# A change to a kernel

A Trainium2 kernel in raw Bass. Each change is traced through the code before it is run; then its result is given, and at the end why.

## The inputs

The reference program's inputs, by name, type and shape:

~~~text
x: float32 [128, 128, 256]
adj: float32 [128, 128]
L0_gnn_b: float32 [128]
L1_gnn_w_qkv: float32 [256, 768]
L1_gnn_w_proj: float32 [256, 256]
L1_gnn_b_proj: float32 [256]
L1_gnn_ln_gamma: float32 [256]
L1_gnn_ln_beta: float32 [256]
~~~

## The kernel

This version passes the check below. Parts that the changes do not touch are left out, as marked.

~~~python
from contextlib import ExitStack
import numpy as np
import concourse.bass as bass
from concourse import mybir
B, N, D = 128, 128, 256
H, HD = 8, 32
G = 4
STEPS = B // G
P = 128
DC = D // P
HC = P // HD
UNITS = G * DC
WS = 16.0
MS = 32.0
MASKED = -1e30
SCALE = float(HD) ** -0.5 / (WS * WS)
EPS = 1e-5
SC_SLOTS = 4
ROW_TILES = 4
SLOTS = 3
SUM_SEL = 2.0 ** -8
ROW_SEL = 2.0 ** -8
OS = WS * ROW_SEL / SUM_SEL
PAIR = 2 * DC
ACT_CONST = 6
DVE_CONST = 18
def build(nc, x, adj, bias0, w_qkv, w_proj, b_proj, gamma, beta, out):
    F32, F16, BF16 = mybir.dt.float32, mybir.dt.float16, mybir.dt.bfloat16
    ALU, ACT, AX = mybir.AluOpType, mybir.ActivationFunctionType, mybir.AxisListType
    with ExitStack() as ctx:
        def sb(name, shape, dt=F32):
            return ctx.enter_context(nc.sbuf_tensor(name, shape, dt))
        def ps(name, shape, dt=F32):
            return ctx.enter_context(nc.psum_tensor(name, shape, dt))
        def sem(name):
            return ctx.enter_context(nc.semaphore(name))
        adj_sb = sb("adj_sb", [P, N])
        w_sb = sb("w_sb", [P, DC, 3 * D])
# ... lines 39 to 45 left out
        w_hi = sb("w_hi", [P, DC, 3 * D], F16)
        w_lo = sb("w_lo", [P, DC, 3 * D], F16)
        adjT_hi = sb("adjT_hi", [P, N], F16)
        adjT_lo = sb("adjT_lo", [P, N], F16)
        mask_n = sb("mask_n", [P, 2, N], BF16)
        ident_rep = sb("ident_rep", [P, ROW_TILES, ROW_TILES, HD], BF16)
# ... lines 52 to 54 left out
        bp_rows = sb("bp_rows", [P, D], F16)
        bias_ones = sb("bias_ones", [P, P], F16)
        identf = sb("identf", [P, P])
        identb = sb("identb", [P, P], BF16)
# ... lines 59 to 96 left out
        o_sb = sb("o_sb", [P, G, D])
# ... lines 98 to 104 left out
        sc_ps = [ps(f"sc_ps{i}", [P, HC, N]) for i in range(SC_SLOTS)]
        a_ps = [ps(f"a_ps{i}", [P, G * N]) for i in range(2)]
        sum_ps = ps("sum_ps", [P, 4, N])
        pv_ps = ps("pv_ps", [P, PAIR, N])
        o_ps = sum_ps[:, 2:4].rearrange("p c n -> p (c n)")
        core_load = sem("core_load")
        adj_load = sem("adj_load")
        c_load = sem("c_load")
        pool_const = sem("pool_const")
        act_const = sem("act_const")
        dve_const = sem("dve_const")
# ... lines 116 to 130 left out
        v_ready = sem("v_ready")
        qk_psum = sem("qk_psum")
# ... lines 133 to 151 left out
        o_psum = sem("o_psum")
        o_ready = sem("o_ready")
# ... lines 154 to 161 left out
        mask_psum = sem("mask_psum")
        mask_ready = sem("mask_ready")
# ... lines 164 to 166 left out
        def wait(eng, s, value):
            if value > 0:
                eng.wait_ge(s, value)
        def pipeline(step):
            for t in range(STEPS + 2):
                step(t, t % SLOTS, t < STEPS, 1 <= t <= STEPS, t >= 2, t + 1 < STEPS, t + 2 < STEPS, t + 3 < STEPS)
        block = ctx.enter_context(nc.Block())
        @block.sync
        def _(sp):
# ... lines 176 to 182 left out
            def copy_x(t):
                wait(sp, copied, 16 * t)
                nc.sync.dma_start(out.rearrange("(g b) n d -> g (b n) d", b=G)[t],
                                  x.rearrange("(g b) n d -> g (b n) d", b=G)[t]).then_inc(copied, 16)
            def load_x(t, par):
                wait(sp, h_ready, G * (t - 2))
                sp.wait_ge(x_loaded, 16 * t)
                nc.sync.dma_start(x_sb[:, par], xg[t]).then_inc(x_loaded, 16)
            def first_transposes():
                for part, ready in enumerate((hhi_ready, hlo_ready)):
                    sp.wait_ge(ready, G)
                    nc.sync.dma_start_transpose(hT[:, 0, part].rearrange("p b c n -> p (b c) n"),
                                                h_parts[:, 0, part].rearrange("p b d -> p (b d)")).then_inc(
                                                    hT_in if part else hT_first, 16)
            def transpose_h(t, par):
                wait(sp, v_psum, 2 * (t - 2))
                sp.wait_ge(hhi_ready, G * (t + 1))
                sp.wait_ge(hlo_ready, G * (t + 1))
                nc.sync.dma_start_transpose(hT[:, par].rearrange("p a b c n -> p (a b c) n"),
                                            h_parts[:, par].rearrange("p a b d -> p (a b d)")).then_inc(hT_in, 16)
            ORDER = ("C0 T0 X0").split()
            def step(t, k, a, e, d, prep, norm, load):
                for what in ORDER:
                    kind, i = what[0], int(what[1])
                    if kind == "C" and a:
                        copy_x(t)
                    elif kind == "T" and prep:
                        transpose_h(t + 1, (k + 1) % SLOTS)
                    elif kind == "X" and load:
                        load_x(t + 3, k)
            load_x(1, 1)
            first_transposes()
            load_x(2, 2)
            pipeline(step)
        @block.tensor
        def _(pe):
            pe.wait_ge(adj_load, 16)
            pe.wait_ge(pool_const, 1)
            nc.tensor.transpose(sc_ps[0][:, 0, :], adj_sb[:], identf[:]).then_inc(adjT_ps, 1)
            pe.wait_ge(act_const, 2)
            pe.wait_ge(dve_const, 3)
            def layer0(t, par, i):
                pe.wait_ge(qkhi_ready, 4 * t + 3 + i)
                pe.wait_ge(qklo_ready, 4 * t + 3 + i)
# ... lines 227 to 266 left out
            def mask_scores(t, j, e):
                if e:
                    pe.wait_ge(p_ready, UNITS * (t - 1) + HC * (j + 1))
                elif j == 1:
                    pe.wait_ge(smax_ready, HC)
                put_mask(mask_q)
            def scores(t, j):
                pe.wait_ge(qkhi_ready, 4 * t + 2 * j + 2)
                pe.wait_ge(qklo_ready, 4 * t + 2 * j + 2)
# ... lines 276 to 282 left out
            def transpose_max(t):
                pe.wait_ge(smax_twice, t + 1)
                nc.tensor.transpose(sc_ps[0][:, 0, :], smax[:].rearrange("p i s j b -> p (i s j b)"),
                                    identf[:]).then_inc(maxT_psum, 1)
            def mask_scores_T(g, j, a):
# ... lines 288 to 291 left out
                else:
                    pe.wait_ge(p_ready, UNITS * g + HC)
                put_mask(mask_k)
            def scores_T(g, j):
                for b in range(G):
                    for k, q in ((qk_hi, qk_hi), (qk_hi, qk_lo), (qk_lo, qk_hi)):
                        for i in range(HC):
                            head = slice(HD * i, HD * (i + 1))
# ... lines 300 to 306 left out
            def values(g, par, u):
# ... lines 308 to 311 left out
                if u == 0:
                    pe.wait_ge(p_ready, UNITS * (g + 1))
                    wait(pe, oT_ready, 2 * g)
                    wait(pe, rsum_ready, g)
                    wait(pe, o_ready, G * g)
                for i in range(HC):
                    h = HC * j + i
                    nc.tensor.matmul(pv_ps[HD * i:HD * (i + 1), u % PAIR], v_sb[:, par, b, HD * h:HD * (h + 1)],
# ... lines 320 to 324 left out
            def spread(g, i):
# ... lines 326 to 330 left out
                for n in range(PAIR):
                    mm = nc.tensor.matmul(pv_ps[:, n], sel_row[:, PAIR * i + n].rearrange("p h d -> p (h d)"), rpair[:],
                                          start=True, stop=True)
                mm.then_inc(r_psum, 1)
            def project_o(g, b):
                pe.wait_ge(ohi_ready, 2 * g + b // 2 + 1)
                pe.wait_ge(olo_ready, G * g + b + 1)
                wait(pe, o_ready, G * g + b)
                if b == 0:
                    pe.wait_ge(rsum_ready, g + 1)
                if g == 0 and b == 0:
                    pe.wait_ge(act_const, ACT_CONST)
                    pe.wait_ge(dve_const, DVE_CONST)
                nc.tensor.matmul(o_ps, bias_ones[:], bp_rows[:], start=True, stop=False)
                for k, (o, w) in enumerate(((oT_hi, wp_hi), (oT_hi, wp_lo), (oT_lo, wp_hi))):
                    for j in range(DC):
                        mm = nc.tensor.matmul(o_ps, o[:, b, j], w[:, j], start=False, stop=(k == 2 and j == DC - 1))
                mm.then_inc(o_psum, 1)
            ORDER = ("Q0 Y0 Y1 Y2 Y3 N0 E0 Q1 R0 Q2 K0 S0 R1 O0 Q3 O1 L0 N1 E1 O2 L1 O3 K1 S1 V0 V1 P0 P1 P2 P3 M0").split()
            def step(t, k, a, e, d, prep, norm, load):
                if t == 0:
                    pe.wait_ge(pool_const, 2)
                    pe.wait_ge(act_const, 3)
                    pe.wait_ge(dve_const, 5)
                    for way in range(2):
                        for c in range(ROW_TILES):
                            mm = nc.tensor.matmul(sc_ps[1 + way][:, c], ident_rep[:, c].rearrange("p r k -> p (r k)"),
                                                  mask_n[:, way], start=True, stop=True)
                        mm.then_inc(mask_psum, 1)
                    pe.wait_ge(mask_ready, 2)
                if t == 1:
                    pe.wait_ge(pool_const, 6)
                    pe.wait_ge(act_const, 4)
                for what in ORDER:
                    kind, i = what[0], int(what[1])
                    if kind == "L" and a:
                        layer0(t, k, i)
                    elif kind == "Q" and a:
                        project_qk(t, k, i)
                    elif kind == "V" and a:
                        project_v(t, k, i)
                    elif kind == "K" and a:
                        mask_scores(t, i, e)
                    elif kind == "S" and a:
                        scores(t, i)
                    elif kind == "M" and a:
                        transpose_max(t)
                    elif kind == "N" and e:
                        mask_scores_T(t - 1, i, a)
                    elif kind == "E" and e:
                        scores_T(t - 1, i)
                    elif kind == "P" and e:
                        values(t - 1, (k + 2) % SLOTS, i)
                    elif kind == "Y" and d:
                        values(t - 2, (k + 1) % SLOTS, PAIR + i)
                    elif kind == "R" and d:
                        spread(t - 2, i)
                    elif kind == "O" and d:
                        project_o(t - 2, i)
            pipeline(step)
        @block.scalar
        def _(act):
            def mask_constants():
                act.wait_ge(pool_const, 2)
                nc.scalar.activation(ident_rep[:], identb[:].rearrange("p (c k) -> p c k", k=HD).unsqueeze(2).to_broadcast(
                    [P, ROW_TILES, ROW_TILES, HD]), ACT.Copy).then_inc(act_const, 1)
            def row_constants():
                act.wait_ge(dve_const, 8)
                nc.scalar.activation(ms_sel[:], ms_rows[:].unsqueeze(2).to_broadcast([P, UNITS, N]), ACT.Copy,
                                     scale=MS / ROW_SEL).then_inc(act_const, 1)
            def later_constants():
                nc.scalar.activation(wp_hi[:], wp_sb[:], ACT.Copy, scale=WS).then_inc(act_const, 1)
                nc.scalar.activation(bp_parts[:, 0], bproj_sb[:], ACT.Copy).then_inc(act_const, 1)
            def rectify(t, par, b):
                if b == 0:
                    act.wait_ge(norm1, 4 * (t + 1))
                    wait(act, hlo_ready, G * t)
                nc.scalar.activation(h_sb[:, b], x_sb[:, par, b], ACT.Relu, bias=shift1[:, par, b:b + 1],
                                     scale=rstd1[:, par, b:b + 1]).then_inc(h_ready, 1)
            def h_high(t, par, b):
                act.wait_ge(h_ready, G * t + b + 1)
                if b == 0:
                    wait(act, a_psum, 2 * (t - 2))
                    wait(act, hT_in, 16 * (t - 2))
                nc.scalar.activation(h_parts[:, par, 0, b], h_sb[:, b], ACT.Copy).then_inc(hhi_ready, 1)
            def take_masks():
                for way, to in enumerate((mask_q, mask_k)):
                    act.wait_ge(mask_psum, way + 1)
                    nc.scalar.activation(to[:], sc_ps[1 + way][:], ACT.Copy).then_inc(mask_ready, 1)
            def layer0_numbers(t, par):
                act.wait_ge(amax_ready, 2 * (t + 1))
                wait(act, kept, t - 2)
                nc.scalar.activation(l0[:, par], amax[:], ACT.Relu, bias=bias0_sb[:, 0:1],
                                     scale=1.0 / WS).then_inc(l0_ready, 1)
            def take_v(t, par, i):
                act.wait_ge(v_psum, 2 * t + i + 1)
                nc.scalar.activation(v_sb[:, par, 2 * i:2 * i + 2].rearrange("p b d -> p (b d)"), a_ps[i][:],
                                     ACT.Copy).then_inc(v_ready, 1)
            def qk_high(t, c):
                act.wait_ge(qk_psum, 4 * t + c + 1)
                if c == 0:
                    wait(act, st_psum, DC * (t - 1))
                nc.scalar.activation(qk_hi[:, t % 2, c // 2, c % 2].rearrange("p b n -> p (b n)"), a_ps[c % 2][:],
                                     ACT.Copy).then_inc(qkhi_ready, 1)
            def max_high(t):
                act.wait_ge(maxT_psum, t + 1)
                wait(act, clo_ready, t)
                nc.scalar.activation(cpart[:], sc_ps[0][:, 0, :], ACT.Copy, scale=max_flag[:, 0:1]).then_inc(chi_ready, 1)
            def exps(g, u):
                j, i = u // HC, u % HC
                act.wait_ge(st_psum, DC * g + j + 1)
                if u == 0:
                    wait(act, pv_psum, UNITS * g)
                nc.scalar.activation(p_sb[:, j, i], sc_ps[i][:], ACT.Exp, scale=SCALE).then_inc(p_ready, 1)
            def take_pv(g, i):
                act.wait_ge(pv_psum, UNITS * g + PAIR * (i + 1))
                if i == 0:
                    wait(act, oT_ready, 2 * g)
                nc.scalar.activation(pv_sb[:, 2 * i:2 * i + 2].rearrange("p b c n -> p (b c) n"), pv_ps[:],
                                     ACT.Copy).then_inc(pv_ready, 1)
            def o_high(g, i):
                act.wait_ge(oT_ready, 2 * g + i + 1)
                if i == 0:
                    wait(act, o_psum, G * g)
                nc.scalar.activation(oT_hi[:, 2 * i:2 * i + 2], oT[:, 2 * i:2 * i + 2], ACT.Copy).then_inc(ohi_ready, 1)
            def take_o(g, b):
                act.wait_ge(o_psum, G * g + b + 1)
                if b == 0:
                    wait(act, tw_ready, G * g)
                nc.scalar.activation(o_sb[:, b], o_ps, ACT.Copy, scale=1.0 / (OS * WS)).then_inc(o_ready, 1)
            ORDER = ("Y0 Q0 E0 E1 E2 Q1 E3 C0 Q2 R0 R1 R2 O0 C1 R3 H0 Q3 H1 H2 H3 O1 E4 E5 O2 E6 E7 O3 V0 L0 A0 M0 V1").split()
            def step(t, k, a, e, d, prep, norm, load):
                if t == 1:
                    row_constants()
                    later_constants()
                for what in ORDER:
                    kind, i = what[0], int(what[1])
                    if kind == "L" and a:
                        layer0_numbers(t, k)
                    elif kind == "Q" and a:
                        qk_high(t, i)
                    elif kind == "V" and a:
                        take_v(t, k, i)
                    elif kind == "M" and a:
                        max_high(t)
                    elif kind == "E" and e:
                        exps(t - 1, i)
                    elif kind == "A" and e:
                        take_pv(t - 1, 0)
                    elif kind == "Y" and d:
                        take_pv(t - 2, 1)
                    elif kind == "O" and d:
                        take_o(t - 2, i)
                    elif kind == "C" and d:
                        o_high(t - 2, i)
                    elif kind == "R" and prep:
                        rectify(t + 1, (k + 1) % SLOTS, i)
                    elif kind == "H" and prep:
                        h_high(t + 1, (k + 1) % SLOTS, i)
            act.wait_ge(adjT_ps, 1)
            nc.scalar.activation(adjT_hi[:], sc_ps[0][:, 0, :], ACT.Copy, scale=WS).then_inc(act_const, 1)
            act.wait_ge(core_load, 16)
            nc.scalar.activation(w_hi[:], w_sb[:], ACT.Copy, scale=WS).then_inc(act_const, 1)
            for b in range(G):
                rectify(0, 0, b)
            for b in range(G):
                h_high(0, 0, b)
            mask_constants()
            take_masks()
            act.wait_ge(c_load, 16 * 5)
            pipeline(step)
        @block.vector
        def _(dve):
            nc.vector.memset(mhalf[:], -0.5).then_inc(dve_const, 1)
            def stats_x(t, par):
                dve.wait_ge(x_loaded, 16 * (t + 1))
                wait(dve, mv1_ready, G * t)
                for b in range(G):
                    nc.vector.bn_stats(st1[:, b], x_sb[:, par, b]).then_inc(stats1, 1)
            def aggregate_x(t):
                dve.wait_ge(stats1, G * (t + 1))
                wait(dve, norm1, 4 * t)
                for b in range(G):
                    nc.vector.bn_aggr(mv1[:, b], st1[:, b]).then_inc(mv1_ready, 1)
            def layer0_max(t, i):
                dve.wait_ge(a_psum, 2 * t + i + 1)
                if i == 0:
                    wait(dve, l0_ready, t)
                nc.vector.tensor_reduce(amax[:, 2 * i:2 * i + 2], a_ps[i][:].rearrange("p (b d) -> p b d", b=2), AX.X,
                                        ALU.max).then_inc(amax_ready, 1)
# ... lines 521 to 536 left out
            def repeat_max(t):
                dve.wait_ge(smax_ready, UNITS * (t + 1))
                nc.vector.tensor_copy(smax[:, :, 1], smax[:, :, 0]).then_inc(smax_twice, 1)
            def max_low(t):
                dve.wait_ge(chi_ready, t + 1)
                wait(dve, st_psum, DC * t)
                nc.vector.scalar_tensor_tensor(crow[:], sc_ps[0][:, 0, :], -1.0 / MS, cpart[:], ALU.mult,
                                               ALU.subtract).then_inc(clo_ready, 1)
# ... lines 545 to 565 left out
            def stats_o(g, b):
                dve.wait_ge(o_ready, G * g + b + 1)
                nc.vector.bn_stats(st2[:, b], o_sb[:, b]).then_inc(stats2, 1)
            def aggregate_o(g):
                dve.wait_ge(stats2, G * (g + 1))
                wait(dve, norm2, 4 * g)
                wait(dve, tw_ready, G * g)
                for b in range(G):
                    nc.vector.bn_aggr(mv2[:, b], st2[:, b]).then_inc(mv2_ready, 1)
            def finish(g, i):
                for b in (i // 2 * 2, i // 2 * 2 + 1):
# ... lines 577 to 582 left out
                    else:
# ... lines 584 to 586 left out
                        nc.vector.scalar_tensor_tensor(y_sb[:, b], t_sb[:, b], base2[:, b:b + 1], beta_sb[:],
                                                       ALU.add, ALU.add).then_inc(y_ready, 1)
            ORDER = ("I0 I1 Q0 I2 O0 Q1 Q2 O1 S0 S1 S2 S3 Q3 B0 X0 B1 B2 L0 B3 L1 G0 S4 S5 S6 S7 F0 U0 F1 F2 F3 X1 M0").split()
            def step(t, k, a, e, d, prep, norm, load):
                if t == 0:
                    row_constants()
                if t == 2:
                    later_constants()
                for what in ORDER:
                    kind, i = what[0], int(what[1])
                    if kind == "I" and d:
                        invert_sums(t - 2, i)
                    elif kind == "O" and d:
                        scale_o(t - 2, i)
                    elif kind == "B" and d:
                        stats_o(t - 2, i)
                    elif kind == "G" and d:
                        aggregate_o(t - 2)
                    elif kind == "F" and d:
                        finish(t - 2, i)
                    elif kind == "S" and a:
                        row_max(t, i)
                    elif kind == "U" and a:
                        repeat_max(t)
                    elif kind == "M" and a:
                        max_low(t)
                    elif kind == "L" and a:
                        layer0_max(t, i)
                    elif kind == "Q" and a:
                        qk_low(t, i)
                    elif kind == "X" and norm:
                        if i == 0:
                            stats_x(t + 2, (k + 2) % SLOTS)
                        else:
                            aggregate_x(t + 2)
            def split_core():
                dve.wait_ge(adjT_ps, 1)
                dve.wait_ge(act_const, 1)
                nc.vector.scalar_tensor_tensor(adjT_lo[:], sc_ps[0][:, 0, :], WS, adjT_hi[:], ALU.mult,
                                               ALU.subtract).then_inc(dve_const, 1)
                dve.wait_ge(core_load, 16)
                dve.wait_ge(act_const, 2)
                nc.vector.scalar_tensor_tensor(w_lo[:], w_sb[:], WS, w_hi[:], ALU.mult,
                                               ALU.subtract).then_inc(dve_const, 1)
            def mask_constants():
                nc.vector.tensor_scalar(mask_n[:, 0], adj_sb[:], 0.0, MASKED, ALU.is_equal, ALU.mult).then_inc(dve_const, 1)
                nc.vector.tensor_scalar(mask_n[:, 1], sc_ps[0][:, 0, :], 0.0, MASKED, ALU.is_equal,
                                        ALU.mult).then_inc(dve_const, 1)
            def row_constants():
                dve.wait_ge(pool_const, 6)
                nc.vector.tensor_reduce(lo_rows[:], lo_pick[:].rearrange("p h u -> p (h u)"), AX.X,
                                        ALU.add).then_inc(dve_const, 1)
                dve.wait_ge(dve_const, 6)
                nc.vector.tensor_scalar(max_flag[:], lo_rows[:], 1.0 / MS, 0.0, ALU.mult, ALU.add).then_inc(dve_const, 1)
                nc.vector.tensor_reduce(ms_rows[:], sel_row[:, :, :, 0], AX.X, ALU.add).then_inc(dve_const, 1)
            def later_constants():
                nc.vector.memset(bias_ones[:], OS * WS).then_inc(dve_const, 1)
                nc.vector.memset(bp_rows[:], 0.0).then_inc(dve_const, 1)
                dve.wait_ge(c_load, 16 * 5)
                dve.wait_ge(act_const, 5)
                nc.vector.scalar_tensor_tensor(wp_lo[:], wp_sb[:], WS, wp_hi[:], ALU.mult,
                                               ALU.subtract).then_inc(dve_const, 1)
                dve.wait_ge(act_const, 6)
                nc.vector.tensor_tensor(bproj_r1[:], bproj_sb[:], bp_parts[:, 0], ALU.subtract).then_inc(dve_const, 1)
                dve.wait_ge(dve_const, DVE_CONST - 6)
                nc.vector.tensor_copy(bp_parts[:, 1], bproj_r1[:]).then_inc(dve_const, 1)
                dve.wait_ge(dve_const, DVE_CONST - 5)
                nc.vector.tensor_tensor(bproj_r2[:], bproj_r1[:], bp_parts[:, 1], ALU.subtract).then_inc(dve_const, 1)
                dve.wait_ge(dve_const, DVE_CONST - 4)
                nc.vector.tensor_copy(bp_parts[:, 2], bproj_r2[:]).then_inc(dve_const, 1)
                dve.wait_ge(dve_const, DVE_CONST - 3)
                for i in range(3):
                    nc.vector.tensor_copy(bp_rows[HD * i:HD * i + 1], bp_parts[HD * i:HD * i + 1, i]).then_inc(dve_const, 1)
            stats_x(0, 0)
            aggregate_x(0)
            split_core()
            mask_constants()
            stats_x(1, 1)
            aggregate_x(1)
            pipeline(step)
        @block.gpsimd
        def _(pool):
            for i, m in enumerate((identf, identb)):
# ... lines 670 to 689 left out
            def o_low(g, b):
                pool.wait_ge(ohi_ready, 2 * g + b // 2 + 1)
                if b == 0:
                    wait(pool, o_psum, G * g)
                nc.gpsimd.tensor_tensor(oT_lo[:, b], oT[:, b], oT_hi[:, b], ALU.subtract).then_inc(olo_ready, 1)
# ... lines 695 to 704 left out
            def keep_l0(g, par):
                pool.wait_ge(l0_ready, g + 1)
                wait(pool, norm2, 4 * g)
                nc.gpsimd.tensor_scalar(l0_kept[:], l0[:, par], 1.0, 0.0, ALU.mult, ALU.add).then_inc(kept, 1)
            def widen(g, b):
                if b == 0:
                    pool.wait_ge(norm2, 4 * (g + 1))
                nc.gpsimd.tensor_scalar(w2_sb[:, b], gamma_sb[:], rstd2[:, b:b + 1], 1.0,
                                        ALU.mult, ALU.add).then_inc(w2_ready, 1)
            def store(g):
                pool.wait_ge(copied, 16 * (g + 1))
                pool.wait_ge(y_ready, G * (g + 1))
                nc.gpsimd.dma_start(og[g], y_sb[:], accum_op=ALU.add).then_inc(stored, 16)
            def later_constants():
# ... lines 719 to 726 left out
                for part in range(2):
                    nc.gpsimd.affine_select(out=sel_row[:], in_=sel_row[:], compare_op=ALU.not_equal, fill=ROW_SEL,
                                            base=-UNITS * part, pattern=[[-1, UNITS], [-HD, HC], [0, HD]],
                                            channel_multiplier=1).then_inc(pool_const, 1)
                    pool.wait_ge(pool_const, 4 + part)
                nc.gpsimd.affine_select(out=lo_pick[:], in_=lo_pick[:], compare_op=ALU.not_equal, fill=-1.0, base=-UNITS,
                                        pattern=[[-HD, HC], [-1, UNITS]], channel_multiplier=1).then_inc(pool_const, 1)
            ORDER = ("C0 C1 C2 C3 H0 H1 H2 H3 N0 W0 W1 W2 K0 W3 D0 X0").split()
            def step(t, k, a, e, d, prep, norm, load):
                if t == 1:
                    pool.wait_ge(c_load, 16 * 5)
                for what in ORDER:
                    kind, i = what[0], int(what[1])
                    if kind == "C" and d:
                        o_low(t - 2, i)
                    elif kind == "X" and norm:
                        invert_std_x(t + 2, (k + 2) % SLOTS)
                    elif kind == "H" and prep:
                        h_low(t + 1, (k + 1) % SLOTS, i)
                    elif kind == "N" and d:
                        normalise_o(t - 2)
                    elif kind == "K" and e:
                        keep_l0(t - 1, (k + 2) % SLOTS)
                    elif kind == "W" and d:
                        widen(t - 2, i)
                    elif kind == "D" and d:
                        store(t - 2)
            pool.wait_ge(dve_const, 1)
            invert_std_x(0, 0)
            for b in range(G):
                h_low(0, 0, b)
            invert_std_x(1, 1)
            later_constants()
            pipeline(step)
            pool.wait_ge(stored, 16 * STEPS)
_INS = ["x", "adj", "L0_gnn_b", "L1_gnn_w_qkv", "L1_gnn_w_proj", "L1_gnn_b_proj", "L1_gnn_ln_gamma", "L1_gnn_ln_beta"]
def kernel(**inputs):
# ... lines 764 to 767 left out
    for name in _INS:
        a = np.ascontiguousarray(inputs[name])
        arrays[f"in_{name}"] = a
        args.append(nc.dram_tensor(f"in_{name}", a.shape, mybir.dt.from_np(a.dtype), kind="ExternalInput").ap())
    out = nc.dram_tensor("out", (B, N, D), mybir.dt.float32, kind="ExternalOutput").ap()
# ... lines 773 to 776 left out
~~~

## The check

Each version is built for the chip and then run in the instruction-level simulator with its race detector on. The run must end, and the outputs must be finite and agree with the reference within bounds. A version can fail by a data race, a semaphore race, a deadlock, NaN or inf, wrong values, a read of memory that it has not written, or a refusal by the build. The simulator fills memory that was never written with NaN and refuses most reads of bytes that still belong to an earlier tile.

## Change 1, to the kernel above

~~~diff
--- before.py
+++ after.py
@@ -22,8 +22,9 @@
 ROW_SEL = 2.0 ** -8
 OS = WS * ROW_SEL / SUM_SEL
 PAIR = 2 * DC
-ACT_CONST = 6
-DVE_CONST = 18
+AWAKE = 26
+ACT_CONST = 5
+DVE_CONST = 19
 def build(nc, x, adj, bias0, w_qkv, w_proj, b_proj, gamma, beta, out):
     F32, F16, BF16 = mybir.dt.float32, mybir.dt.float16, mybir.dt.bfloat16
     ALU, ACT, AX = mybir.AluOpType, mybir.ActivationFunctionType, mybir.AxisListType
@@ -106,7 +107,8 @@
         a_ps = [ps(f"a_ps{i}", [P, G * N]) for i in range(2)]
         sum_ps = ps("sum_ps", [P, 4, N])
         pv_ps = ps("pv_ps", [P, PAIR, N])
-        o_ps = sum_ps[:, 2:4].rearrange("p c n -> p (c n)")
+        def o_ps(g, b):
+            return a_ps[b % 2][:, D:] if g == STEPS - 1 else sum_ps[:, 2:4].rearrange("p c n -> p (c n)")
         core_load = sem("core_load")
         adj_load = sem("adj_load")
         c_load = sem("c_load")
@@ -167,9 +169,15 @@
         def wait(eng, s, value):
             if value > 0:
                 eng.wait_ge(s, value)
-        def pipeline(step):
-            for t in range(STEPS + 2):
-                step(t, t % SLOTS, t < STEPS, 1 <= t <= STEPS, t >= 2, t + 1 < STEPS, t + 2 < STEPS, t + 3 < STEPS)
+        def phases(t):
+            return t % SLOTS, t < STEPS, 1 <= t <= STEPS, 2 <= t < STEPS + 2, t + 1 < STEPS, t + 2 < STEPS, t + 3 < STEPS
+        def pipeline(step, first, order, last):
+            for t in range(STEPS):
+                for what in (first if t == 0 else order):
+                    step(t, what[0], int(what[1]), *phases(t))
+            for what in last:
+                t = STEPS + len(what) - 2
+                step(t, what[0], int(what[1]), *phases(t))
         block = ctx.enter_context(nc.Block())
         @block.sync
         def _(sp):
@@ -195,32 +203,44 @@
                                                 h_parts[:, 0, part].rearrange("p b d -> p (b d)")).then_inc(
                                                     hT_in if part else hT_first, 16)
             def transpose_h(t, par):
+                if t == 1:
+                    sp.wait_ge(qk_psum, 1)
                 wait(sp, v_psum, 2 * (t - 2))
                 sp.wait_ge(hhi_ready, G * (t + 1))
                 sp.wait_ge(hlo_ready, G * (t + 1))
                 nc.sync.dma_start_transpose(hT[:, par].rearrange("p a b c n -> p (a b c) n"),
                                             h_parts[:, par].rearrange("p a b d -> p (a b d)")).then_inc(hT_in, 16)
             ORDER = ("C0 T0 X0").split()
-            def step(t, k, a, e, d, prep, norm, load):
-                for what in ORDER:
-                    kind, i = what[0], int(what[1])
-                    if kind == "C" and a:
-                        copy_x(t)
-                    elif kind == "T" and prep:
-                        transpose_h(t + 1, (k + 1) % SLOTS)
-                    elif kind == "X" and load:
-                        load_x(t + 3, k)
+            FIRST = ("T0 X0 C0").split()
+            LAST = ()
+            def step(t, kind, i, k, a, e, d, prep, norm, load):
+                if kind == "C" and a:
+                    copy_x(t)
+                elif kind == "T" and prep:
+                    transpose_h(t + 1, (k + 1) % SLOTS)
+                elif kind == "X" and load:
+                    load_x(t + 3, k)
             load_x(1, 1)
             first_transposes()
             load_x(2, 2)
-            pipeline(step)
+            pipeline(step, FIRST, ORDER, LAST)
         @block.tensor
         def _(pe):
             pe.wait_ge(adj_load, 16)
             pe.wait_ge(pool_const, 1)
             nc.tensor.transpose(sc_ps[0][:, 0, :], adj_sb[:], identf[:]).then_inc(adjT_ps, 1)
+            pe.wait_ge(pool_const, 2)
             pe.wait_ge(act_const, 2)
-            pe.wait_ge(dve_const, 3)
+            pe.wait_ge(dve_const, 4)
+            for way in range(2):
+                for c in range(ROW_TILES):
+                    mm = nc.tensor.matmul(sc_ps[1 + way][:, c], ident_rep[:, c].rearrange("p r k -> p (r k)"),
+                                          mask_n[:, way], start=True, stop=True)
+                mm.then_inc(mask_psum, 1)
+            for _ in range(AWAKE):
+                nc.tensor.matmul(sc_ps[3][:], identb[:], identb[:].unsqueeze(1).to_broadcast([P, HC, P]),
+                                 start=True, stop=True)
+            pe.wait_ge(dve_const, 6)
             def layer0(t, par, i):
                 pe.wait_ge(qkhi_ready, 4 * t + 3 + i)
                 pe.wait_ge(qklo_ready, 4 * t + 3 + i)
@@ -269,6 +289,8 @@
                     pe.wait_ge(p_ready, UNITS * (t - 1) + HC * (j + 1))
                 elif j == 1:
                     pe.wait_ge(smax_ready, HC)
+                else:
+                    pe.wait_ge(mask_ready, 2)
                 put_mask(mask_q)
             def scores(t, j):
                 pe.wait_ge(qkhi_ready, 4 * t + 2 * j + 2)
@@ -293,6 +315,9 @@
                     pe.wait_ge(p_ready, UNITS * g + HC)
                 put_mask(mask_k)
             def scores_T(g, j):
+                if g == 0 and j == 0:
+                    pe.wait_ge(pool_const, 6)
+                    pe.wait_ge(act_const, 3)
                 for b in range(G):
                     for k, q in ((qk_hi, qk_hi), (qk_hi, qk_lo), (qk_lo, qk_hi)):
                         for i in range(HC):
@@ -313,7 +338,6 @@
                     pe.wait_ge(p_ready, UNITS * (g + 1))
                     wait(pe, oT_ready, 2 * g)
                     wait(pe, rsum_ready, g)
-                    wait(pe, o_ready, G * g)
                 for i in range(HC):
                     h = HC * j + i
                     nc.tensor.matmul(pv_ps[HD * i:HD * (i + 1), u % PAIR], v_sb[:, par, b, HD * h:HD * (h + 1)],
@@ -335,59 +359,52 @@
             def project_o(g, b):
                 pe.wait_ge(ohi_ready, 2 * g + b // 2 + 1)
                 pe.wait_ge(olo_ready, G * g + b + 1)
-                wait(pe, o_ready, G * g + b)
+                if g < STEPS - 1:
+                    wait(pe, o_ready, G * g + b)
+                elif b < 2:
+                    pe.wait_ge(v_ready, 2 * STEPS)
+                else:
+                    pe.wait_ge(o_ready, G * g + b - 1)
                 if b == 0:
                     pe.wait_ge(rsum_ready, g + 1)
                 if g == 0 and b == 0:
                     pe.wait_ge(act_const, ACT_CONST)
                     pe.wait_ge(dve_const, DVE_CONST)
-                nc.tensor.matmul(o_ps, bias_ones[:], bp_rows[:], start=True, stop=False)
+                nc.tensor.matmul(o_ps(g, b), bias_ones[:], bp_rows[:], start=True, stop=False)
                 for k, (o, w) in enumerate(((oT_hi, wp_hi), (oT_hi, wp_lo), (oT_lo, wp_hi))):
                     for j in range(DC):
-                        mm = nc.tensor.matmul(o_ps, o[:, b, j], w[:, j], start=False, stop=(k == 2 and j == DC - 1))
+                        mm = nc.tensor.matmul(o_ps(g, b), o[:, b, j], w[:, j], start=False, stop=(k == 2 and j == DC - 1))
                 mm.then_inc(o_psum, 1)
             ORDER = ("Q0 Y0 Y1 Y2 Y3 N0 E0 Q1 R0 Q2 K0 S0 R1 O0 Q3 O1 L0 N1 E1 O2 L1 O3 K1 S1 V0 V1 P0 P1 P2 P3 M0").split()
-            def step(t, k, a, e, d, prep, norm, load):
-                if t == 0:
-                    pe.wait_ge(pool_const, 2)
-                    pe.wait_ge(act_const, 3)
-                    pe.wait_ge(dve_const, 5)
-                    for way in range(2):
-                        for c in range(ROW_TILES):
-                            mm = nc.tensor.matmul(sc_ps[1 + way][:, c], ident_rep[:, c].rearrange("p r k -> p (r k)"),
-                                                  mask_n[:, way], start=True, stop=True)
-                        mm.then_inc(mask_psum, 1)
-                    pe.wait_ge(mask_ready, 2)
-                if t == 1:
-                    pe.wait_ge(pool_const, 6)
-                    pe.wait_ge(act_const, 4)
-                for what in ORDER:
-                    kind, i = what[0], int(what[1])
-                    if kind == "L" and a:
-                        layer0(t, k, i)
-                    elif kind == "Q" and a:
-                        project_qk(t, k, i)
-                    elif kind == "V" and a:
-                        project_v(t, k, i)
-                    elif kind == "K" and a:
-                        mask_scores(t, i, e)
-                    elif kind == "S" and a:
-                        scores(t, i)
-                    elif kind == "M" and a:
-                        transpose_max(t)
-                    elif kind == "N" and e:
-                        mask_scores_T(t - 1, i, a)
-                    elif kind == "E" and e:
-                        scores_T(t - 1, i)
-                    elif kind == "P" and e:
-                        values(t - 1, (k + 2) % SLOTS, i)
-                    elif kind == "Y" and d:
-                        values(t - 2, (k + 1) % SLOTS, PAIR + i)
-                    elif kind == "R" and d:
-                        spread(t - 2, i)
-                    elif kind == "O" and d:
-                        project_o(t - 2, i)
-            pipeline(step)
+            FIRST = ("Q0 Q1 Q2 K0 S0 Q3 L0 L1 K1 S1 V0 V1 M0").split()
+            LAST = ("N0 E0 Y0 Y1 Y2 Y3 N1 E1 R0 R1 O0 O1 P0 P1 P2 P3 O2 O3 Y0+ Y1+ Y2+ Y3+ R0+ R1+ O0+ O1+ O2+ "
+                    "O3+").split()
+            def step(t, kind, i, k, a, e, d, prep, norm, load):
+                if kind == "L" and a:
+                    layer0(t, k, i)
+                elif kind == "Q" and a:
+                    project_qk(t, k, i)
+                elif kind == "V" and a:
+                    project_v(t, k, i)
+                elif kind == "K" and a:
+                    mask_scores(t, i, e)
+                elif kind == "S" and a:
+                    scores(t, i)
+                elif kind == "M" and a:
+                    transpose_max(t)
+                elif kind == "N" and e:
+                    mask_scores_T(t - 1, i, a)
+                elif kind == "E" and e:
+                    scores_T(t - 1, i)
+                elif kind == "P" and e:
+                    values(t - 1, (k + 2) % SLOTS, i)
+                elif kind == "Y" and d:
+                    values(t - 2, (k + 1) % SLOTS, PAIR + i)
+                elif kind == "R" and d:
+                    spread(t - 2, i)
+                elif kind == "O" and d:
+                    project_o(t - 2, i)
+            pipeline(step, FIRST, ORDER, LAST)
         @block.scalar
         def _(act):
             def mask_constants():
@@ -395,7 +412,7 @@
                 nc.scalar.activation(ident_rep[:], identb[:].rearrange("p (c k) -> p c k", k=HD).unsqueeze(2).to_broadcast(
                     [P, ROW_TILES, ROW_TILES, HD]), ACT.Copy).then_inc(act_const, 1)
             def row_constants():
-                act.wait_ge(dve_const, 8)
+                act.wait_ge(dve_const, 9)
                 nc.scalar.activation(ms_sel[:], ms_rows[:].unsqueeze(2).to_broadcast([P, UNITS, N]), ACT.Copy,
                                      scale=MS / ROW_SEL).then_inc(act_const, 1)
             def later_constants():
@@ -419,6 +436,8 @@
                     nc.scalar.activation(to[:], sc_ps[1 + way][:], ACT.Copy).then_inc(mask_ready, 1)
             def layer0_numbers(t, par):
                 act.wait_ge(amax_ready, 2 * (t + 1))
+                if t == 0:
+                    act.wait_ge(c_load, 16 * 5)
                 wait(act, kept, t - 2)
                 nc.scalar.activation(l0[:, par], amax[:], ACT.Relu, bias=bias0_sb[:, 0:1],
                                      scale=1.0 / WS).then_inc(l0_ready, 1)
@@ -457,48 +476,47 @@
                 act.wait_ge(o_psum, G * g + b + 1)
                 if b == 0:
                     wait(act, tw_ready, G * g)
-                nc.scalar.activation(o_sb[:, b], o_ps, ACT.Copy, scale=1.0 / (OS * WS)).then_inc(o_ready, 1)
+                nc.scalar.activation(o_sb[:, b], o_ps(g, b), ACT.Copy, scale=1.0 / (OS * WS)).then_inc(o_ready, 1)
             ORDER = ("Y0 Q0 E0 E1 E2 Q1 E3 C0 Q2 R0 R1 R2 O0 C1 R3 H0 Q3 H1 H2 H3 O1 E4 E5 O2 E6 E7 O3 V0 L0 A0 M0 V1").split()
-            def step(t, k, a, e, d, prep, norm, load):
-                if t == 1:
+            FIRST = ("R0 R1 H0 R2 H1 R3 H2 H3 Q0 Q1 Q2 Q3 V0 M0 L0 V1 Z0 Z1").split()
+            LAST = ("E0 E1 E2 E3 Y0 E4 E5 E6 E7 C0 C1 O0 O1 A0 O2 O3 Y0+ C0+ C1+ O0+ O1+ O2+ O3+").split()
+            def step(t, kind, i, k, a, e, d, prep, norm, load):
+                if kind == "L" and a:
+                    layer0_numbers(t, k)
+                elif kind == "Q" and a:
+                    qk_high(t, i)
+                elif kind == "V" and a:
+                    take_v(t, k, i)
+                elif kind == "M" and a:
+                    max_high(t)
+                elif kind == "E" and e:
+                    exps(t - 1, i)
+                elif kind == "A" and e:
+                    take_pv(t - 1, 0)
+                elif kind == "Y" and d:
+                    take_pv(t - 2, 1)
+                elif kind == "O" and d:
+                    take_o(t - 2, i)
+                elif kind == "C" and d:
+                    o_high(t - 2, i)
+                elif kind == "R" and prep:
+                    rectify(t + 1, (k + 1) % SLOTS, i)
+                elif kind == "H" and prep:
+                    h_high(t + 1, (k + 1) % SLOTS, i)
+                elif kind == "Z" and i == 0:
                     row_constants()
+                elif kind == "Z":
                     later_constants()
-                for what in ORDER:
-                    kind, i = what[0], int(what[1])
-                    if kind == "L" and a:
-                        layer0_numbers(t, k)
-                    elif kind == "Q" and a:
-                        qk_high(t, i)
-                    elif kind == "V" and a:
-                        take_v(t, k, i)
-                    elif kind == "M" and a:
-                        max_high(t)
-                    elif kind == "E" and e:
-                        exps(t - 1, i)
-                    elif kind == "A" and e:
-                        take_pv(t - 1, 0)
-                    elif kind == "Y" and d:
-                        take_pv(t - 2, 1)
-                    elif kind == "O" and d:
-                        take_o(t - 2, i)
-                    elif kind == "C" and d:
-                        o_high(t - 2, i)
-                    elif kind == "R" and prep:
-                        rectify(t + 1, (k + 1) % SLOTS, i)
-                    elif kind == "H" and prep:
-                        h_high(t + 1, (k + 1) % SLOTS, i)
             act.wait_ge(adjT_ps, 1)
             nc.scalar.activation(adjT_hi[:], sc_ps[0][:, 0, :], ACT.Copy, scale=WS).then_inc(act_const, 1)
-            act.wait_ge(core_load, 16)
-            nc.scalar.activation(w_hi[:], w_sb[:], ACT.Copy, scale=WS).then_inc(act_const, 1)
+            mask_constants()
             for b in range(G):
                 rectify(0, 0, b)
-            for b in range(G):
-                h_high(0, 0, b)
-            mask_constants()
+                if b > 0:
+                    h_high(0, 0, b - 1)
+            h_high(0, 0, G - 1)
             take_masks()
-            act.wait_ge(c_load, 16 * 5)
-            pipeline(step)
+            pipeline(step, FIRST, ORDER, LAST)
         @block.vector
         def _(dve):
             nc.vector.memset(mhalf[:], -0.5).then_inc(dve_const, 1)
@@ -587,66 +605,68 @@
                         nc.vector.scalar_tensor_tensor(y_sb[:, b], t_sb[:, b], base2[:, b:b + 1], beta_sb[:],
                                                        ALU.add, ALU.add).then_inc(y_ready, 1)
             ORDER = ("I0 I1 Q0 I2 O0 Q1 Q2 O1 S0 S1 S2 S3 Q3 B0 X0 B1 B2 L0 B3 L1 G0 S4 S5 S6 S7 F0 U0 F1 F2 F3 X1 M0").split()
-            def step(t, k, a, e, d, prep, norm, load):
-                if t == 0:
+            FIRST = ("Q0 Q1 Q2 S0 S1 Q3 S2 S3 L0 Z0 S4 S5 S6 S7 U0 L1 M0 X0 X1 Z1").split()
+            LAST = ("I0 I1 I2 O0 O1 B0 B1 B2 B3 G0 I0+ I1+ I2+ O0+ O1+ F0 F1 F2 F3 B0+ B1+ B2+ B3+ G0+ F0+ F1+ "
+                    "F2+ F3+").split()
+            def step(t, kind, i, k, a, e, d, prep, norm, load):
+                if kind == "I" and d:
+                    invert_sums(t - 2, i)
+                elif kind == "O" and d:
+                    scale_o(t - 2, i)
+                elif kind == "B" and d:
+                    stats_o(t - 2, i)
+                elif kind == "G" and d:
+                    aggregate_o(t - 2)
+                elif kind == "F" and d:
+                    finish(t - 2, i)
+                elif kind == "S" and a:
+                    row_max(t, i)
+                elif kind == "U" and a:
+                    repeat_max(t)
+                elif kind == "M" and a:
+                    max_low(t)
+                elif kind == "L" and a:
+                    layer0_max(t, i)
+                elif kind == "Q" and a:
+                    qk_low(t, i)
+                elif kind == "X" and norm:
+                    if i == 0:
+                        stats_x(t + 2, (k + 2) % SLOTS)
+                    else:
+                        aggregate_x(t + 2)
+                elif kind == "Z" and i == 0:
                     row_constants()
-                if t == 2:
+                elif kind == "Z":
                     later_constants()
-                for what in ORDER:
-                    kind, i = what[0], int(what[1])
-                    if kind == "I" and d:
-                        invert_sums(t - 2, i)
-                    elif kind == "O" and d:
-                        scale_o(t - 2, i)
-                    elif kind == "B" and d:
-                        stats_o(t - 2, i)
-                    elif kind == "G" and d:
-                        aggregate_o(t - 2)
-                    elif kind == "F" and d:
-                        finish(t - 2, i)
-                    elif kind == "S" and a:
-                        row_max(t, i)
-                    elif kind == "U" and a:
-                        repeat_max(t)
-                    elif kind == "M" and a:
-                        max_low(t)
-                    elif kind == "L" and a:
-                        layer0_max(t, i)
-                    elif kind == "Q" and a:
-                        qk_low(t, i)
-                    elif kind == "X" and norm:
-                        if i == 0:
-                            stats_x(t + 2, (k + 2) % SLOTS)
-                        else:
-                            aggregate_x(t + 2)
-            def split_core():
+            def mask_constants():
                 dve.wait_ge(adjT_ps, 1)
                 dve.wait_ge(act_const, 1)
                 nc.vector.scalar_tensor_tensor(adjT_lo[:], sc_ps[0][:, 0, :], WS, adjT_hi[:], ALU.mult,
                                                ALU.subtract).then_inc(dve_const, 1)
-                dve.wait_ge(core_load, 16)
-                dve.wait_ge(act_const, 2)
-                nc.vector.scalar_tensor_tensor(w_lo[:], w_sb[:], WS, w_hi[:], ALU.mult,
-                                               ALU.subtract).then_inc(dve_const, 1)
-            def mask_constants():
                 nc.vector.tensor_scalar(mask_n[:, 0], adj_sb[:], 0.0, MASKED, ALU.is_equal, ALU.mult).then_inc(dve_const, 1)
                 nc.vector.tensor_scalar(mask_n[:, 1], sc_ps[0][:, 0, :], 0.0, MASKED, ALU.is_equal,
                                         ALU.mult).then_inc(dve_const, 1)
+            def split_core():
+                dve.wait_ge(core_load, 16)
+                nc.vector.tensor_scalar(w_hi[:], w_sb[:], WS, 0.0, ALU.mult, ALU.add).then_inc(dve_const, 1)
+                dve.wait_ge(dve_const, 5)
+                nc.vector.scalar_tensor_tensor(w_lo[:], w_sb[:], WS, w_hi[:], ALU.mult,
+                                               ALU.subtract).then_inc(dve_const, 1)
             def row_constants():
                 dve.wait_ge(pool_const, 6)
                 nc.vector.tensor_reduce(lo_rows[:], lo_pick[:].rearrange("p h u -> p (h u)"), AX.X,
                                         ALU.add).then_inc(dve_const, 1)
-                dve.wait_ge(dve_const, 6)
+                dve.wait_ge(dve_const, 7)
                 nc.vector.tensor_scalar(max_flag[:], lo_rows[:], 1.0 / MS, 0.0, ALU.mult, ALU.add).then_inc(dve_const, 1)
                 nc.vector.tensor_reduce(ms_rows[:], sel_row[:, :, :, 0], AX.X, ALU.add).then_inc(dve_const, 1)
             def later_constants():
                 nc.vector.memset(bias_ones[:], OS * WS).then_inc(dve_const, 1)
                 nc.vector.memset(bp_rows[:], 0.0).then_inc(dve_const, 1)
                 dve.wait_ge(c_load, 16 * 5)
-                dve.wait_ge(act_const, 5)
+                dve.wait_ge(act_const, 4)
                 nc.vector.scalar_tensor_tensor(wp_lo[:], wp_sb[:], WS, wp_hi[:], ALU.mult,
                                                ALU.subtract).then_inc(dve_const, 1)
-                dve.wait_ge(act_const, 6)
+                dve.wait_ge(act_const, 5)
                 nc.vector.tensor_tensor(bproj_r1[:], bproj_sb[:], bp_parts[:, 0], ALU.subtract).then_inc(dve_const, 1)
                 dve.wait_ge(dve_const, DVE_CONST - 6)
                 nc.vector.tensor_copy(bp_parts[:, 1], bproj_r1[:]).then_inc(dve_const, 1)
@@ -659,11 +679,11 @@
                     nc.vector.tensor_copy(bp_rows[HD * i:HD * i + 1], bp_parts[HD * i:HD * i + 1, i]).then_inc(dve_const, 1)
             stats_x(0, 0)
             aggregate_x(0)
+            mask_constants()
             split_core()
-            mask_constants()
             stats_x(1, 1)
             aggregate_x(1)
-            pipeline(step)
+            pipeline(step, FIRST, ORDER, LAST)
         @block.gpsimd
         def _(pool):
             for i, m in enumerate((identf, identb)):
@@ -709,6 +729,8 @@
             def widen(g, b):
                 if b == 0:
                     pool.wait_ge(norm2, 4 * (g + 1))
+                if g == 0 and b == 0:
+                    pool.wait_ge(c_load, 16 * 5)
                 nc.gpsimd.tensor_scalar(w2_sb[:, b], gamma_sb[:], rstd2[:, b:b + 1], 1.0,
                                         ALU.mult, ALU.add).then_inc(w2_ready, 1)
             def store(g):
@@ -732,32 +754,31 @@
                 nc.gpsimd.affine_select(out=lo_pick[:], in_=lo_pick[:], compare_op=ALU.not_equal, fill=-1.0, base=-UNITS,
                                         pattern=[[-HD, HC], [-1, UNITS]], channel_multiplier=1).then_inc(pool_const, 1)
             ORDER = ("C0 C1 C2 C3 H0 H1 H2 H3 N0 W0 W1 W2 K0 W3 D0 X0").split()
-            def step(t, k, a, e, d, prep, norm, load):
-                if t == 1:
-                    pool.wait_ge(c_load, 16 * 5)
-                for what in ORDER:
-                    kind, i = what[0], int(what[1])
-                    if kind == "C" and d:
-                        o_low(t - 2, i)
-                    elif kind == "X" and norm:
-                        invert_std_x(t + 2, (k + 2) % SLOTS)
-                    elif kind == "H" and prep:
-                        h_low(t + 1, (k + 1) % SLOTS, i)
-                    elif kind == "N" and d:
-                        normalise_o(t - 2)
-                    elif kind == "K" and e:
-                        keep_l0(t - 1, (k + 2) % SLOTS)
-                    elif kind == "W" and d:
-                        widen(t - 2, i)
-                    elif kind == "D" and d:
-                        store(t - 2)
+            FIRST = ("H0 H1 H2 H3 Z0 X0 ").split()
+            LAST = ("C0 C1 C2 C3 N0 W0 W1 W2 W3 K0 D0 C0+ C1+ C2+ C3+ N0+ W0+ W1+ W2+ W3+ D0+").split()
+            def step(t, kind, i, k, a, e, d, prep, norm, load):
+                if kind == "C" and d:
+                    o_low(t - 2, i)
+                elif kind == "X" and norm:
+                    invert_std_x(t + 2, (k + 2) % SLOTS)
+                elif kind == "H" and prep:
+                    h_low(t + 1, (k + 1) % SLOTS, i)
+                elif kind == "Z":
+                    later_constants()
+                elif kind == "N" and d:
+                    normalise_o(t - 2)
+                elif kind == "K" and e:
+                    keep_l0(t - 1, (k + 2) % SLOTS)
+                elif kind == "W" and d:
+                    widen(t - 2, i)
+                elif kind == "D" and d:
+                    store(t - 2)
             pool.wait_ge(dve_const, 1)
             invert_std_x(0, 0)
             for b in range(G):
                 h_low(0, 0, b)
             invert_std_x(1, 1)
-            later_constants()
-            pipeline(step)
+            pipeline(step, FIRST, ORDER, LAST)
             pool.wait_ge(stored, 16 * STEPS)
 _INS = ["x", "adj", "L0_gnn_b", "L1_gnn_w_qkv", "L1_gnn_w_proj", "L1_gnn_b_proj", "L1_gnn_ln_gamma", "L1_gnn_ln_beta"]
 def kernel(**inputs):
~~~

### Trace

1. Hunks in order.
- Constants: `AWAKE = 26`, `ACT_CONST` 6 to 5, `DVE_CONST` 18 to 19.
- `o_ps` becomes a function: `a_ps[b % 2][:, D:]` for g = 31, `sum_ps[:, 2:4]` otherwise.
- `pipeline` takes `first`, `order`, `last`; a trailing "+" means t = STEPS + 1.
- Sync: `qk_psum` wait in `transpose_h(1)`; FIRST is T0 X0 C0.
- Tensor: mask matmuls into `sc_ps[1]`, `sc_ps[2]` move up; 26 dummy matmuls go to `sc_ps[3]`; waits on `mask_ready`, `pool_const`, `act_const` move; `wait(pe, o_ready, G * g)` leaves `values`; `project_o` waits change; FIRST and LAST are new.
- Scalar: `w_hi` leaves; `c_load` wait moves to `layer0_numbers`; constants become Z0, Z1; new FIRST and LAST.
- Vector: `w_hi` arrives in `split_core`; `mask_constants` comes first; constants renumbered; new FIRST and LAST.
- Pool: `c_load` wait moves to `widen`; `later_constants` becomes Z0; new FIRST and LAST.

2. Do the constant counts agree? Scalar: `adjT_hi` 1, `ident_rep` 2, `ms_sel` 3, `wp_hi` 4, `bp_parts` 5. That matches `ACT_CONST`, the vector waits for 4 and 5, and the wait for 3 in `scores_T`. Vector: memset 1, `adjT_lo` 2, `mask_n` 3 and 4, `w_hi` 5, `w_lo` 6, `lo_rows` 7, `max_flag` 8, `ms_rows` 9, `bias_ones` 10, `bp_rows` 11, `wp_lo` 12, `bproj_r1` 13, `bp_parts[:, 1]` 14, `bproj_r2` 15, `bp_parts[:, 2]` 16, three copies 19. `DVE_CONST - 6` is 13, after `bproj_r1`. All counts agree.

3. Are the early mask matmuls and dummies safe? They wait for `pool_const` 2 (`identb`), `act_const` 2 (`ident_rep`) and `dve_const` 4 (both halves of `mask_n`). The dummies multiply bf16 by bf16, 4 × 128 = 512 columns, one bank, in `sc_ps[3]`; scalar then reads only `sc_ps[1]` and `sc_ps[2]`. The first `put_mask` now has `pe.wait_ge(mask_ready, 2)`. `sc_ps[0]` is read by scalar, then by vector behind `act_const` 1, and PE continues to projections only after `dve_const` 6.

4. Can `hT_in >= 16` be met by the wrong transpose? Scalar now runs R0 (t=1) before Q0, so `hlo_ready` 8 may arrive early. `if t == 1: sp.wait_ge(qk_psum, 1)` keeps the second increment behind the first projection, whose own waits are in left-out lines. With that order the old increment is consumed first.

5. Does FIRST lock up? Scalar R0 needs `norm1` 8: pool's `invert_std_x(1, 1)` precedes its pipeline, and vector's `aggregate_x(1)` precedes its own. Sync T0 needs `hlo_ready` 8, from pool H3, which depends on scalar H3 (or earlier), ahead of scalar Q0. PE Q0 needs only the first transposes. Vector Z0 waits for `pool_const` 6, from pool Z0 after H3. No cycle shows.

6. Do the `c_load` moves leave an unguarded read? `layer0_numbers(0)` waits before `bias0_sb`; Z1 on scalar follows L0; vector Z1 waits itself. `widen(0, 0)` waits before `gamma_sb`. `normalise_o` is partly left out.

7. New `o_ps` for g = 31: `project_o(31, 0)` and `(31, 1)` wait `v_ready` 64, so scalar has finished with both `a_ps` banks. b = 2 waits `o_ready` 125, that is `take_o(31, 0)`; b = 3 waits 126. The alternating banks hold.

8. What did the wait removed from `values` do? `sum_ps` is [128, 4, 128] fp32, 4 × 128 × 4 = 2048 bytes: exactly one bank, and for g < 31 `o_ps` is its upper half. `values` at u = 0 waits `rsum_ready`, which marks the sums as consumed, and `project_o` at b = 0 waits `rsum_ready, g + 1`. So `values` evidently writes sums into that bank; the exact line is left out. The removed wait held those writes until all four `take_o(g - 1, b)` had read `o_ps`.

9. Middle trip, t = 10: PE does O3 (g=8), K1, S1, V0, V1, then P0 (g=9). Is `take_o(8, 3)` finished? K1 waits `p_ready` 80, which is E7, and scalar's O3 comes after E7, so that wait does not cover it. Vector runs B3 (waiting `o_ready` 36) before L1, and L1 reads `a_ps[1]`, which V1 overwrites. V1's wait on `amax_ready` is in left-out lines, but that reuse requires one. So the steady state is plausibly ordered through vector.

10. Last trips. PE LAST reads `... R0 R1 O0 O1 P0 P1 P2 P3 O2 O3 Y0+ ...` at t = 32. O0 and O1 are `project_o(30, 0)` and `(30, 1)`; since 30 is not STEPS - 1 they write `sum_ps[:, 2:4]`. P0 is `values(31, u=0)` directly behind O1. The visible waits of P0:
- `p_ready` 256: scalar E7, and scalar LAST has `E4 E5 E6 E7 C0 C1 O0 O1 A0`, so E7 precedes O0 and O1.
- `oT_ready` 62: `scale_o(30)`, already required by scalar C1, ahead of O0.
- `rsum_ready` 31: already required by `project_o(30, 0)`.

None implies `take_o(30, 1)`, that is `o_ready` 122. `project_o(30, 1)` itself waited only for 121.

11. Is there another path? No V or L runs at t = 32, so the chain of step 9 is gone. Vector B1 waits for `take_o(30, 1)`, but PE waits on nothing after B1 before P0. When `project_o(30, 1)` raises `o_psum` to 122, scalar begins reading the upper half of the bank over all 128 partitions while PE proceeds to sums in the lower half. The Trainium skill's PSUM page says two engines on one bank and quadrant at once collide even at disjoint columns, with no arbitration. Nothing orders this pair.

12. A second consequence: O2 and O3 of g = 30 follow P3 with `start=True` over the whole bank, before Y0+ adds units 4 to 7. The same page says a first matmul clears the written bits of the whole bank in the quadrants it touches. If the sums of group 31 accumulate across u, as `sel_row`'s per-unit rows suggest, Y0+ would overwrite the sums of units 0 to 3, giving zeros to invert. The accumulation flags are left out, so this stays secondary.

13. Remaining LAST orders: scalar A0 needs `pv_psum` from P3, ahead of O2 on PE, so no lock. Vector F0 and F2 for g = 30 after O1+ need pool N0 and W0 to W3, which depend on G0, already passed; scalar O0+ then gets `tw_ready` 124. No cycle.

14. Weighing: the unordered P0 writes against `take_o(30, 1)` come first, on every schedule the waits allow; the cleared bits would corrupt group 31 afterwards. The forecast is a PSUM bank conflict between TensorE and ScalarE in the tail. The remaining doubt is the unseen sum matmul in `values`.

Verdict before the run: it fails with a data race (chance of passing: 12 in 100).

### Result

The version failed with a data race.

~~~text
PsumBankConflict: PSUM bank conflict (core 0): Activation READ(sum_ps) and the earlier PE WRITE(sum_ps) both use PSUM bank 6, partitions 0-31, and nothing orders them: the earlier instruction is PE instruction #14102 and engine Activation is only synchronized with PE instructions through #14097.
Prior Instruction I-15865 :  PE Matmult out=[dt.float32@sum_ps_set:[[512, 32], [1, 128]]] in=[dt.float32@p_sb_set:[[4096, 128], [1, 128]], dt.float32@sel_sum_set:[[256, 128], [1, 32]]] start_tensor_calc=True stop_tensor_calc=False tile_size=(128, 32) tile_position=(0, 0) 
Current Instruction I-18245 : ACT Activation wait:S[o_psum]>=122 out=[dt.float32@o_sb_set+256:[[1024, 128], [1, 256]]] in=[dt.float32@sum_ps_set+256:[[512, 128], [1, 256]], 0, 0.00390625, 0] func=ActivationFunctionType.Copy  update:S[o_ready]++1
~~~

## Trying a fix

Steps 10 and 11 found this. PE instruction #14102, a sum matmul of `values(31, 0)`, writes bank 6; Activation, waiting `o_psum` 122, is `take_o(30, 1)`, synchronized only through #14097. P0 needs `o_ready` 124, so O2 and O3 must precede it, and A0 must follow scalar's O3.

~~~diff
--- before.py
+++ after.py
@@ -339,4 +339,5 @@
                     wait(pe, oT_ready, 2 * g)
                     wait(pe, rsum_ready, g)
+                    wait(pe, o_ready, G * g)
                 for i in range(HC):
                     h = HC * j + i
@@ -378,5 +379,5 @@
             ORDER = ("Q0 Y0 Y1 Y2 Y3 N0 E0 Q1 R0 Q2 K0 S0 R1 O0 Q3 O1 L0 N1 E1 O2 L1 O3 K1 S1 V0 V1 P0 P1 P2 P3 M0").split()
             FIRST = ("Q0 Q1 Q2 K0 S0 Q3 L0 L1 K1 S1 V0 V1 M0").split()
-            LAST = ("N0 E0 Y0 Y1 Y2 Y3 N1 E1 R0 R1 O0 O1 P0 P1 P2 P3 O2 O3 Y0+ Y1+ Y2+ Y3+ R0+ R1+ O0+ O1+ O2+ "
+            LAST = ("N0 E0 Y0 Y1 Y2 Y3 N1 E1 R0 R1 O0 O1 O2 O3 P0 P1 P2 P3 Y0+ Y1+ Y2+ Y3+ R0+ R1+ O0+ O1+ O2+ "
                     "O3+").split()
             def step(t, kind, i, k, a, e, d, prep, norm, load):
@@ -480,5 +481,5 @@
             ORDER = ("Y0 Q0 E0 E1 E2 Q1 E3 C0 Q2 R0 R1 R2 O0 C1 R3 H0 Q3 H1 H2 H3 O1 E4 E5 O2 E6 E7 O3 V0 L0 A0 M0 V1").split()
             FIRST = ("R0 R1 H0 R2 H1 R3 H2 H3 Q0 Q1 Q2 Q3 V0 M0 L0 V1 Z0 Z1").split()
-            LAST = ("E0 E1 E2 E3 Y0 E4 E5 E6 E7 C0 C1 O0 O1 A0 O2 O3 Y0+ C0+ C1+ O0+ O1+ O2+ O3+").split()
+            LAST = ("E0 E1 E2 E3 Y0 E4 E5 E6 E7 C0 C1 O0 O1 O2 O3 A0 Y0+ C0+ C1+ O0+ O1+ O2+ O3+").split()
             def step(t, kind, i, k, a, e, d, prep, norm, load):
                 if kind == "L" and a:
~~~

The wait for `o_ready` 124 puts every read of group 30's `o_ps` before the sums of group 31. With O2 and O3 ahead of P0, no `start=True` of group 30 clears bits between P3 and Y0+. The new risk is a lock: `project_o(30, 3)` needs scalar's O2, which no longer stands behind A0, so none shows. A second fault may remain in the last trip's `a_ps` use or in left-out waits. Chance of passing: 87 in 100.

The patched version passed the check.

The pass shows that the reordered tail neither locks nor races. The patched version was not run on a chip. The patch cures the fault and gives up issuing `values(31, 0)` to `values(31, 3)` ahead of `project_o(30, 2)` and `project_o(30, 3)`. The wait also returns for earlier groups, where it is likely redundant; limiting it to `g == STEPS - 1` is another choice, resting on left-out lines. No hunk was tested alone.

## Why change 1 failed

The deciding rule is in the Trainium skill's PSUM page: TensorE writing and ScalarE reading one bank and quadrant at once collide even at disjoint columns, raising an error and giving wrong data. Before the change, the `o_ready` wait in `values` protected these lines, and one `ORDER` kept O3 ahead of P0 in the tail too. A chip is exposed whenever the two overlap (not run).

The trace in hindsight. Steps 10 and 11 decided it, and the waits counted in step 10 hold. Step 6 calls `normalise_o` partly left out, but none of its body is printed. Steps 8 and 9 leaned on left-out lines. The message confirms step 8's sum write at columns 0 to 127 of `sum_ps`. The check raised nothing before group 31, which supports step 9's ordered steady state; the vector chain remains the likely reason. Step 12's second fault was not run by itself; `start_tensor_calc=True stop_tensor_calc=False` fits an open group without proving that it spans units. The patched version does not have it, since O2 and O3 of group 30 now come before P0.

To carry over. When a wait is removed because steady-state order implies it, and the same change gives the tail its own order, walk the tail for each bank and quadrant shared by two buffers and find what orders the reader's last access before the next matmul into it, disjoint columns included.
